# A change to a kernel

A Trainium2 kernel in raw Bass. Each change is traced through the code before it is run; then its result is given, and at the end why.

## The inputs

From the reference program:

~~~python
kernel_name = 'mk_early_fusion_embed_d2_tok_img1024_r4_03e2ab'
~~~

The reference program's inputs, by name, type and shape:

~~~text
x: float32 [16, 256, 256, 1]
x_txt: int32 [16, 32]
L0_tok_Wa: float32 [1024, 1]
L0_tok_ba: float32 [1]
L0_tok_Wd1: float32 [3072, 3]
L0_tok_bd1: float32 [3]
L0_tok_Wd2: float32 [12288, 3]
L0_tok_bd2: float32 [3]
L0_tok_Wd3: float32 [49152, 3]
L0_tok_bd3: float32 [3]
L0_txt_weight: float32 [50257, 256]
L0_txt_lora_A: float32 [50257, 8]
L0_txt_lora_B: float32 [8, 256]
L0_attn_Wq: float32 [256, 1024]
L0_attn_bq: float32 [1024]
L0_attn_Wk: float32 [256, 1024]
L0_attn_bk: float32 [1024]
L0_attn_Wv: float32 [256, 1024]
L0_attn_bv: float32 [1024]
L0_attn_Wo: float32 [1024, 256]
L0_attn_bo: float32 [256]
L0_ffn_g1: float32 [256]
L0_ffn_Wq: float32 [256, 256]
L0_ffn_Wdkv: float32 [256, 128]
L0_ffn_Wuk: float32 [128, 256]
L0_ffn_Wuv: float32 [128, 256]
L0_ffn_Wo: float32 [256, 256]
L0_ffn_g2: float32 [256]
L0_ffn_gate_w: float32 [256, 8]
L0_ffn_w1: float32 [8, 256, 512]
L0_ffn_w2: float32 [8, 512, 256]
L1_attn_U: float32 [256, 32]
L1_ffn_gate_w: float32 [256, 16]
L1_ffn_gate_b: float32 [16]
L1_ffn_ew1: float32 [16, 256, 512]
L1_ffn_ew3: float32 [16, 256, 512]
L1_ffn_ew2: float32 [16, 512, 256]
L1_ffn_sw1: float32 [2, 256, 512]
L1_ffn_sw3: float32 [2, 256, 512]
L1_ffn_sw2: float32 [2, 512, 256]
~~~

## The kernel

This version passes the check below. Parts that the changes do not touch are left out, as marked.

~~~python
from contextlib import ExitStack
import concourse.bass as bass
import numpy as np
from concourse import mybir
ALU = mybir.AluOpType
ACT = mybir.ActivationFunctionType
AX = mybir.AxisListType
F32 = mybir.dt.float32
F32R = mybir.dt.float32r
BF16 = mybir.dt.bfloat16
I32 = mybir.dt.int32
B, IMG, TXT, D = 16, 256, 32, 256
S = IMG + TXT
TR = 96
NJ = S // TR
NT = B * NJ
NTOK = B * S
KD = D // 128
LN_EPS, RMS_EPS = 1e-5, 1e-6
BANK = 512
NEG = -1e30
class Tally:
    def __init__(self, sem, per, ahead=0):
        self.sem, self.per, self.ahead = sem, per, ahead
    def now(self, b, n):
        assert isinstance(b, int) or self.ahead + n > 0
        return b * self.per + (self.ahead + n)
    def before(self, b, n):
        assert self.ahead + n > self.per
        return b * self.per + (self.ahead + n - self.per)
def wait(eng, tally, b, n):
    if isinstance(b, int) and b * tally.per + tally.ahead + n <= 0:
        return
    eng.wait_ge(tally.sem, tally.now(b, n))
class Chain:
    def __init__(self, eng, sem):
        self.eng, self.sem, self.n = eng, sem, 0
# ... lines 38 to 42 left out
    def __init__(self, eng, sem, per, ahead=0):
        self.eng, self.tally, self.n = eng, Tally(sem, per, ahead), 0
# ... lines 45 to 53 left out
def slot(b, j=None):
    return bass.ds(b * NJ, NJ) if j is None else bass.ds(b * NJ + j, 1)
# ... lines 56 to 61 left out
def split_low(dve, to, src, high):
    return dve.tensor_tensor(to, src, high.bitcast(F32), ALU.subtract)
# ... lines 64 to 69 left out
def stage_front(nc, A, keep, sem, sb, pb):
    ident = keep["ident"]
# ... lines 72 to 75 left out
    low = sb("low", [128, 1024], F32)
    high = sb("high", [128, 1024], F32)
# ... lines 78 to 105 left out
    ident_done, same_done = keep["ident_done"], sem("same_done")
# ... lines 107 to 109 left out
    text_done, rows_done, text_stored = sem("text_done"), sem("rows_done"), sem("text_stored")
# ... lines 111 to 113 left out
    with nc.Block() as block:
# ... lines 115 to 181 left out
        def _(dve):
# ... lines 183 to 241 left out
            def synthesise(src, lv, t, dst, cols):
                n = 512 >> 2 * lv
                rows = n // cols
# ... lines 245 to 272 left out
class Heads:
    def __init__(self, nc, sem, sb, pb, name, n_heads, lead, pack, causal, split, use, ring):
        self.nh, self.lead, self.pack, self.causal, self.split, self.use, self.ring = n_heads, lead, pack, causal, split, use, ring
        self.gw = 128 // pack
        self.prob = sb(name + "_prob", [TR, 2, NJ, S], F32)
        self.prob_t = sb(name + "_prob_t", [TR, 2, 2 if split else 1, NJ, S], F32R if split else F32)
        self.neg_max = sb(name + "_neg_max", [TR, 2, NJ], F32)
        self.row_sum = sb(name + "_row_sum", [TR, 2, NJ], F32)
        self.inv_sum = sb(name + "_inv_sum", [TR, 2, NJ], F32)
        self.p_t_all = pb(f"{name}_p_t", [TR, NJ, BANK], F32)
        self.p_t = [self.p_t_all[:, kt] for kt in range(NJ)]
        self.p_o = pb(name + "_p_o", [128, BANK], F32)
        n = n_heads
        self.scored = Tally(sem(name + "_scored"), NJ * n)
        self.max_done = Tally(sem(name + "_max_done"), NJ * n)
        self.exp_done = Tally(sem(name + "_exp_done"), NJ * n)
        self.inv_done = Tally(sem(name + "_inv_done"), n)
        self.scaled = Tally(sem(name + "_scaled"), NJ * n)
        self.turned = Tally(sem(name + "_turned"), n)
        self.na = 1 if split else 2
        self.copied = Tally(sem(name + "_copied"), self.na * n)
        self.copied2 = Tally(sem(name + "_copied2"), n)
        self.weighted = Tally(sem(name + "_weighted"), n)
        self.heads_out = Tally(sem(name + "_heads_out"), n // pack)
# ... lines 297 to 299 left out
        for hd in range(self.nh if isinstance(b, int) else self.lead, self.nh + self.lead):
            step(hd)
    def pe_scores(self, pe, b, hd, claim, q, k, mask=None):
# ... lines 303 to 311 left out
    def pe_turn(self, pe, b, hd, ident):
        wait(pe, self.copied, b, self.na * hd)
        wait(pe, self.copied2, b, hd)
        for j in range(NJ):
            wait(pe, self.scaled, b, NJ * hd + j + 1)
            for kt in range(j + 1 if self.causal else NJ):
                mm = pe.transpose(self.p_t[kt][:, TR * j:TR * j + TR],
                                  self.prob[:, hd % 2, j, TR * kt:TR * kt + TR], ident[0:TR, 0:TR])
        mm.then_inc(self.turned.sem, 1)
# ... lines 321 to 323 left out
        at = self.gw * (hd % self.pack)
        for kt in range(NJ):
# ... lines 326 to 337 left out
    def pe_steps(self, pe, b, claim, q, k, v, ident, mask=None, extra=None, late=None):
# ... lines 339 to 371 left out
        for kt in range(self.na):
# ... lines 373 to 401 left out
    def dve_copy(self, dve, b, hd):
        self.copies(dve, b, hd)
        if self.split:
            wait(dve, self.copied, b, hd + 1)
            split_low(dve, self.prob_t[:, hd % 2, 1], self.p_t_all[:, :, 0:S], self.prob_t[:, hd % 2, 0]).then_inc(self.copied2.sem, 1)
            return
        n0 = 2 * TR if self.causal else 0
        dve.tensor_copy(self.prob_t[:, hd % 2, 0, 2, n0:S], self.p_t[2][:, n0:S]).then_inc(self.copied2.sem, 1)
    def dve_out(self, dve, b, hd, out):
        if hd % self.pack == self.pack - 1:
            to, bias = out(hd // self.pack)
            wait(dve, self.weighted, b, hd + 1)
            if bias is None:
                dve.tensor_copy(to, self.p_o[:, 0:S]).then_inc(self.heads_out.sem, 1)
            else:
                dve.tensor_scalar(to, self.p_o[:, 0:S], bias, None, ALU.add).then_inc(self.heads_out.sem, 1)
# ... lines 418 to 422 left out
    def dve_steps(self, dve, b, out, extra=None, late=None):
        def step(hd):
# ... lines 425 to 430 left out
            self.dve_copy(dve, b, hd)
            if not (isinstance(b, int) and hd == self.nh):
                self.dve_out(dve, b, hd - 1, out)
            if hd in (late or {}):
# ... lines 435 to 448 stand in the diff
        self.t0 = BANK - 5 * TR
        self.col = [0, 3 * TR, 5 * TR]
        self.scored = Tally(sem(name + "_scored"), NJ * n)
        self.max_done = Tally(sem(name + "_max_done"), NJ * n)
# ... lines 453 to 460 stand in the diff
    def steps(self, b, step):
        for hd in range(self.nh if isinstance(b, int) else self.lead, self.nh + self.lead):
            step(hd)
    def place(self, hd, j):
        u = self.use(hd) + (j == 2)
        at = TR if j == 1 else 0
        return self.ring[u % len(self.ring)][0:TR, at:at + TR * (j + 1)]
    def pe_scores(self, pe, b, hd, claim, q, k, mask):
        for j in range(NJ):
            if j != 1:
                claim(pe, b, self.use(hd) + (j == 2))
            to = self.place(hd, j)
            for part in range(2):
# ... lines 474 to 480 stand in the diff
                at = self.t0 + self.col[kt] + TR * (j - kt)
# ... lines 482 to 508 stand in the diff
    def act_exps(self, act, b, hd):
# ... lines 510 to 512 left out
            act.activation(self.prob[:, hd % 2, self.row[j]:self.row[j] + TR * (j + 1)], self.place(hd, j), ACT.Exp,
                           bias=self.neg_max[:, hd % 2, j:j + 1]).then_inc(self.exp_done.sem, 1)
# ... lines 515 to 527 stand in the diff
                self.act_out(act, b, hd - 2)
            self.act_exps(act, b, hd + 1)
# ... lines 530 to 535 left out
    def dve_max(self, dve, b, hd):
        wait(dve, self.exp_done, b, NJ * (hd - 1))
# ... lines 538 to 551 stand in the diff
        def step(hd):
# ... lines 553 to 558 stand in the diff
class Ring:
    def __init__(self, banks, freed):
        self.banks, self.freed = banks, freed
        assert len(freed) % len(banks) == 0
    def bank(self, u):
        return self.banks[u % len(self.banks)]
# ... lines 565 to 573 left out
class Norm:
    def __init__(self, sem, sb, name, ahead):
        self.stats = sb(name + "_stats", [TR, NJ, 6], F32)
        self.mv = sb(name + "_mv", [TR, NJ, 2], F32)
        self.stats_done = Tally(sem(name + "_stats_done"), NJ, ahead * NJ)
        self.stats_seen = sem(name + "_stats_seen")
        self.mv_done = Tally(sem(name + "_mv_done"), NJ, ahead * NJ)
        self.power = Power(sem, sb, name, ahead)
    def dve_stats(self, dve, src, at):
# ... lines 583 to 585 left out
        dve.sem_inc(self.stats_seen, 1)
# ... lines 587 to 595 left out
class Power:
    def __init__(self, sem, sb, name, ahead):
        self.inv = sb(name + "_inv", [TR, NJ], F32)
        self.eps_done = Tally(sem(name + "_eps_done"), 1, ahead)
        self.done = Tally(sem(name + "_inv_done"), 1, ahead)
# ... lines 601 to 613 left out
def stage_attention(nc, A, keep, sem, sb, pb):
    h, ident = keep["h"], keep["ident"]
    NH, HD = 16, 64
    E = NH * HD
    KE = E // 128
# ... lines 619 to 629 left out
    q_t = sb("q_t", [128, 2, 2, 2, S], F32R)
    k_t = sb("k_t", [128, 2, 2, S], F32R)
    v = sb("v", [TR, 2, 2, NJ, 3, HD], F32R)
    o_t = sb("o_t", [128, 2, S], F32)
    raw = sb("raw", [128, 2, E], F32)
    banks = [pb(f"ring{i}", [128, BANK], F32) for i in range(4)]
    LEAD = 2
# ... lines 637 to 642 left out
    for hd in steps:
# ... lines 644 to 648 left out
    def at_use(*what):
        return order.index(what)
    heads = Heads(nc, sem, sb, pb, "attn", NH, LEAD, 2, False, True, lambda hd: at_use("s", hd, 0), banks)
    q_high, q_low = Tally(sem("q_high"), KE), Tally(sem("q_low"), KE)
    k_high, k_low = Tally(sem("k_high"), KE), Tally(sem("k_low"), KE)
    v_high, v_low = Tally(sem("v_high"), KE), Tally(sem("v_low"), KE)
# ... lines 655 to 662 left out
    ring = Ring(banks, freed)
    qk_full, v_full = Tally(sem("qk_full"), 2 * KE), Tally(sem("v_full"), KE)
    out_done = Tally(sem("out_done"), 2 * KE)
# ... lines 666 to 670 left out
    zero = sb("zero_rows", [128, 1, D], F32)
# ... lines 672 to 678 left out
    with nc.Block() as block:
# ... lines 680 to 713 left out
        def _(act):
# ... lines 715 to 725 left out
            def qk_parts(m):
                def parts(act, b):
                    wait(act, qk_full, b, 2 * m + 1)
                    for i in range(2):
                        r = slice(HD * i, HD * i + HD)
                        ins = act.activation(q_t[r, m % 2, i, 0], ring.bank(at_use("q", m))[r, 0:S], ACT.Identity, bias=bq[r, m % KE:m % KE + 1])
# ... lines 732 to 736 left out
            def v_parts(m):
                def parts(act, b):
                    wait(act, v_full, b, m + 1)
                    wait(act, heads.weighted, b, 2 * m - 2)
                    for j in range(NJ):
                        ins = split_high(act, v[:, m % 2, 0, j, 0::2], full_v(m, j))
# ... lines 743 to 754 left out
        def _(pe):
# ... lines 756 to 765 left out
            def project_qk(m):
                def both(pe, b):
# ... lines 768 to 837 left out
        def _(dve):
# ... lines 839 to 849 left out
            def qk_parts(m):
                def parts(dve, b):
                    wait(dve, q_high, b, m + 1)
                    for i in range(2):
                        r = slice(HD * i, HD * i + HD)
                        ins = biased_low(q_t[r, m % 2, i, 1], ring.bank(at_use("q", m))[r, 0:S], bq[r, m % KE:m % KE + 1], q_t[r, m % 2, i, 0])
# ... lines 856 to 877 left out
            def v_parts(m):
                def parts(dve, b):
                    wait(dve, v_high, b, m + 1)
                    for j in range(NJ):
                        ins = split_low(dve, v[:, m % 2, 1, j, 0::2], full_v(m, j), v[:, m % 2, 0, j, 0::2])
                    ins.then_inc(v_low.sem, 1)
                return parts
            def add(m):
                def parts(dve, b):
                    wait(dve, h_done, b, 2 * m)
                    for i, tiles in enumerate(halves):
                        n = tiles.stop - tiles.start
                        wait(dve, out_done, b, 2 * m + i + 1)
                        to = h[:, bass.ds(b * NJ + tiles.start, n)]
                        part = ring.bank(at_use("o", m, i))[0:TR, 0:D * n].rearrange("p (j d) -> p j d", j=n)
                        dve.tensor_tensor(to, part, to, ALU.add).then_inc(h_done.sem, 1)
# ... lines 894 to 905 left out
            with dve.Fori(0, B) as b:
                heads.dve_steps(dve, b, out, extra, late)
def stage_latent(nc, A, keep, sem, sb, pb):
    h, rows, ident, logits = keep["h"], keep["rows"], keep["ident"], keep["logits0"]
# ... lines 910 to 919 stand in the diff
    wdkv = sb("lwdkv", [128, 2, KD, 128], F32R)
    wo = sb("lwo", [128, KD, D], F32)
    low_rows = sb("low_rows", [128, 1], F32)
# ... lines 923 to 927 left out
    ident_b = sb("ident_b", [TR, TR], BF16)
# ... lines 929 to 947 stand in the diff
    LEAD = 8
    R_AT, C_AT = 11, 12
    q_at = {13: KE, 15: KE + 1, 17: KE + 2, 19: KE + 3}
# ... lines 951 to 955 left out
    for hd in range(LEAD, NH + LEAD):
        order += [("s", hd + 1, i) for i in range(2)]
        for n, at in (("q", q_at), ("k", k_at), ("v", v_at)):
# ... lines 959 to 964 left out
        order += [("z", z_at[hd])] if hd in z_at else []
# ... lines 966 to 976 stand in the diff
    logits_done = Tally(sem("logits_done"), 1, 1)
    r_t_high, r_t_done = Tally(sem("r_t_high"), KD, KD), Tally(sem("r_t_done"), KD, KD)
    halves = (slice(0, 2), slice(2, NJ))
    empties = {"q": lambda m: (q_done, m + 1), "k": lambda m: (k_done, m + 1), "v": lambda m: (v_done, m + 1),
               "s": lambda hd, i: (heads.exp_done, NJ * hd + 2 + i), "o": lambda i: (x1_done, 2 + i),
# ... lines 982 to 987 left out
    ring = Ring(banks, freed)
# ... lines 989 to 996 left out
    sq2_done = Tally(sem("sq2_done"), NJ)
# ... lines 998 to 1004 stand in the diff
    w_in, consts, padded = sem("lat_w_in"), sem("lat_consts"), sem("padded")
    weights_high, weights_padded, pool_seen = sem("weights_high"), sem("weights_padded"), sem("pool_seen")
    with nc.Block() as block:
        @block.sync
        def _(sp):
            sp.dma_start(wq0[:, :, :], rows_of(A["L0_ffn_Wq"])).then_inc(w_in, 16)
            sp.dma_start(wdkv0[:, :, :], rows_of(A["L0_ffn_Wdkv"])).then_inc(w_in, 16)
            sp.dma_start(wuk0[:, :], A["L0_ffn_Wuk"]).then_inc(w_in, 16)
            sp.dma_start(wuv0[:, :], A["L0_ffn_Wuv"]).then_inc(w_in, 16)
# ... lines 1014 to 1018 left out
        def _(pool):
            pool.memset(low_of[:, :], -1.0).then_inc(padded, 1)
            pool.wait_ge(padded, 1)
            pool.affine_select(out=low_of[:, :], in_=low_of[:, :], compare_op=ALU.is_ge, fill=0.0, base=-HD,
                               pattern=[[-HP, 4]], channel_multiplier=1).then_inc(padded, 1)
            pool.wait_ge(padded, 2)
            pool.affine_select(out=low_of[:, :], in_=low_of[:, :], compare_op=ALU.is_ge, fill=0.0, base=HP - 1,
                               pattern=[[HP, 4]], channel_multiplier=-1).then_inc(padded, 1)
# ... lines 1027 to 1032 stand in the diff
            pool.affine_select(out=ident_b[:, :], in_=ident_b[:, :], compare_op=ALU.not_equal, fill=1.0, base=0,
                               pattern=[[-1, TR]], channel_multiplier=1).then_inc(consts, 1)
# ... lines 1035 to 1051 stand in the diff
            act.sem_inc(heads.out_done.sem, heads.out_done.ahead)
            def mean_squares(src, to, at, src_done, done):
# ... lines 1054 to 1057 left out
            def t_copies(act, b):
                for k in range(KD):
                    act.wait_ge(turned_t.sem, turned_t.now(b, k + 1))
                    act.activation(t_t[:, k], ring.bank(at_use("t", k))[:, 0:S], ACT.Copy).then_inc(t_t_done.sem, 1)
            def o_copies(act, b):
                for k in range(KD):
                    act.wait_ge(turned_o.sem, turned_o.now(b, k + 1))
                    act.activation(o_t[:, k], ring.bank(at_use("w", k))[:, 0:S], ACT.Copy).then_inc(o_t_done.sem, 1)
# ... lines 1066 to 1070 left out
            def c_part(act, b):
                wait(act, c_full, b, 2)
                split_high(act, c_t[:, 0], ring.bank(at_use("c", 0))[:, 0:S]).then_inc(c_high.sem, 1)
            def k_part(m):
                def part(act, b):
                    wait(act, k_full, b, m + 1)
                    split_high(act, k_t[:, 0, m % KE], ring.bank(at_use("k", m))[:, 0:S]).then_inc(k_high.sem, 1)
# ... lines 1078 to 1080 left out
            for k in range(KD):
                act.activation(wq[:, 0, k], wq0[:, k], ACT.Copy, scale=HD ** -0.5).then_inc(weights_high, 1)
# ... lines 1083 to 1101 left out
        def _(pe):
# ... lines 1103 to 1141 left out
            def project_v(m):
                def project(pe, b):
# ... lines 1144 to 1146 left out
                    for j in range(NJ):
                        mm = matmul3(pe, ring.bank(u)[0:TR, 128 * j:128 * j + 128], parts(c_t, slice(TR * j, TR * j + TR)), parts(wuv, cols),
                                     True, True)
                    mm.then_inc(v_full.sem, 1)
                return project
            def turn_z(g):
# ... lines 1153 to 1159 stand in the diff
                    wait(pe, heads.z_done, b, 2 * k + 2)
                    u = at_use("w", k)
                    ring.claim(pe, b, u)
                    for j in range(NJ):
                        mm = pe.transpose(ring.bank(u)[:, TR * j:TR * j + TR], o_rows[:, j, 128 * k:128 * k + 128], ident[0:TR, 0:TR])
# ... lines 1165 to 1175 left out
            def router(pe, b):
# ... lines 1177 to 1179 left out
                for j in range(NJ):
                    for k in range(KD):
                        mm = pe.matmul(ring.bank(u)[0:TR, NE * j:NE * j + NE], t_t[:, k, TR * j:TR * j + TR], gate[:, k],
                                       start=k == 0, stop=k == KD - 1)
                mm.then_inc(gated.sem, 1)
# ... lines 1185 to 1199 stand in the diff
            turn(xr, xr_done, turned_r, "r", at_first)
            pe.wait_ge(consts, 7)
            pe.wait_ge(weights_padded, 13)
            pe.wait_ge(w_in, 16 * 8)
            project_c(pe, -1)
            wait(pe, c_done, -1, 2)
            for m in range(KE, 2 * KE):
# ... lines 1207 to 1212 stand in the diff
            heads.pe_scores(pe, -1, NH, claim, q(-1), keys, masks)
            heads.pe_steps(pe, -1, claim, q(-1), keys, values(-1), ident, masks, None, {22: turn_z(4)})
            wait(pe, heads.exp_done, -1, NJ * (NH + LEAD + 1))
            extra = {}
            for hd in range(LEAD, NH + LEAD):
# ... lines 1218 to 1222 left out
            late[O_AT] = result
            late[T_AT] = join(lambda pe, b: turn(t_rows, t_done, turned_t, "t", at_now(b), b), late[T_AT])
# ... lines 1225 to 1230 stand in the diff
            dve.sem_inc(logits_done.sem, logits_done.ahead)
            def prepare(tile, row, at):
# ... lines 1233 to 1238 stand in the diff
            def r_low(at):
                for k in range(KD):
                    dve.wait_ge(r_t_high.sem, at(r_t_high, k + 1))
                    dve.scalar_tensor_tensor(out=r_t[:, 1, k], in0=ring.bank(at_use("r", k))[:, 0:S], scalar=g1[:, k:k + 1],
# ... lines 1243 to 1255 stand in the diff
            prepare(lambda j: h[:, j:j + 1], lambda j: rows[:, j:j + 1], at_first)
            prepare2(lambda j: rows[:, j:j + 1], at_first)
            dve.wait_ge(w_in, 16 * 8)
            dve.wait_ge(weights_high, 5)
            for k in range(KD):
                ins = dve.scalar_tensor_tensor(out=wq[:, 1, k], in0=wq0[:, k], scalar=HD ** -0.5, in1=wq[:, 0, k].bitcast(F32),
                                               op0=ALU.mult, op1=ALU.subtract)
            ins.then_inc(weights_padded, 1)
            split_low(dve, wuk[:, 1], wuk0[:, :], wuk[:, 0]).then_inc(weights_padded, 1)
            split_low(dve, wuv[:, 1], wuv0[:, :], wuv[:, 0]).then_inc(weights_padded, 1)
            split_low(dve, wdkv[:, 1], wdkv0[:, :, :], wdkv[:, 0]).then_inc(weights_padded, 1)
            r_low(at_first)
            def c_copy(dve, b):
                wait(dve, c_high, b, 2)
                split_low(dve, c_t[:, 1], ring.bank(at_use("c", 0))[:, 0:S], c_t[:, 0]).then_inc(c_done.sem, 1)
            def q_stack(m):
                def stack(dve, b):
# ... lines 1273 to 1285 stand in the diff
                    wait(dve, k_high, b, m + 1)
                    split_low(dve, k_t[:, 1, m % KE], ring.bank(at_use("k", m))[:, 0:S], k_t[:, 0, m % KE]).then_inc(k_done.sem, 1)
                return copy
            def v_copy(m):
# ... lines 1290 to 1298 stand in the diff
                    i, n = j // 2, j % 2
                    dve.wait_ge(out_full.sem, out_full.now(b, i + 1))
                    to = rows[:, slot(b, j)]
                    dve.tensor_tensor(to, ring.bank(at_use("o", i))[0:TR, D * n:D * n + D].unsqueeze(1), to, ALU.add).then_inc(x1_done.sem, 1)
            def routed_rows(dve, b):
                dve.wait_ge(rms2.done.sem, rms2.done.now(b, 1))
                for j in range(NJ):
                    dve.scalar_tensor_tensor(out=t_rows[:, j:j + 1], in0=rows[:, slot(b, j)], scalar=rms2.inv[:, j:j + 1],
                                             in1=g2[:, :].unsqueeze(1), op0=ALU.mult, op1=ALU.mult).then_inc(t_done.sem, 1)
# ... lines 1308 to 1339 left out
class Routing:
    def __init__(self, sem, sb, pb, name, n_experts, slots):
        self.ne = n_experts
        shape = [TR, NT, n_experts]
        self.work = sb(name + "_work", shape, F32)
        self.pick = sb(name + "_pick", shape, F32)
        self.first = sb(name + "_first", shape, F32)
        self.second = sb(name + "_second", shape, F32)
        self.top = sb(name + "_top", [TR, 2, NT], F32)
        self.best = sb(name + "_best", [TR, NT], F32)
        self.mask = sb(name + "_mask", shape, F32)
        self.place = sb(name + "_place", shape, F32)
        self.total = sb(name + "_total", [128, NT, n_experts], F32)
        self.until = sb(name + "_until", [128, NT, n_experts], F32)
        self.rank = sb(name + "_rank", [TR, n_experts], F32)
        self.tri = sb(name + "_tri", [TR, TR], F32)
        self.ones = sb(name + "_ones", [128, 128], F32)
        self.slot_f = sb(name + "_slot_f", [TR, 2, NT], F32)
        self.slot = slots
        half = NT // 2 if NT * n_experts > BANK else NT
        self.halves = [slice(a, a + half) for a in range(0, NT, half)]
        self.p_before = [pb(f"{name}_p_before{i}", [128, BANK], F32) for i in range(len(self.halves))]
        self.p_total = [pb(f"{name}_p_total{i}", [128, BANK], F32) for i in range(len(self.halves))]
        self.consts = sem(name + "_consts")
        self.mask_ready, self.counted = sem(name + "_mask_ready"), sem(name + "_counted")
        self.n_counts = 0
# ... lines 1366 to 1376 left out
        for i, (src, to) in enumerate(((scores, self.first), (self.work[:, :, :], self.second))):
# ... lines 1378 to 1388 left out
        for i, part in enumerate(self.halves):
# ... lines 1390 to 1397 left out
        for i, part in enumerate(self.halves):
# ... lines 1399 to 1405 left out
        for i, part in enumerate(self.halves):
# ... lines 1407 to 1413 left out
class Experts:
    def __init__(self, nc, sem, sb, pb, name, tile_rows, turns, per_set, gated, fixed=False, n_raw=2, n_x=2):
        self.r, self.n, self.turns, self.per_set, self.gated, self.fixed = tile_rows, 3 * tile_rows, turns, per_set, gated, fixed
        self.ct = f = 2 * per_set
        self.n_x = n_x
        r, n = self.r, self.n
        self.x = sb(name + "_x", [r, n_x, 3, D], F32)
        self.x_t = sb(name + "_x_t", [128, 2, 2, KD, n], F32R)
        shapes = [[KD, 512], [KD, 512], [4, D]] if gated else [[KD, 512], [4, D]]
        self.pieces = range(len(shapes))
        sets = 1 if fixed else 2
        self.w = [sb(f"{name}_w{p}", [128, sets, 2, *shape], F32R) for p, shape in enumerate(shapes)]
        self.raw = [sb(f"{name}_raw{i}", [128, 1024], F32) for i in range(n_raw)]
        self.act = sb(name + "_act", [128, 2, n], F32)
        self.hid_a = sb(name + "_hid_a", [128, 2, 2, 2, n], F32R)
        self.hid_b = sb(name + "_hid_b", [128, 2, 2, n], F32R)
        self.y = sb(name + "_y", [r, 2, 3, D], F32) if not fixed else None
        self.p_x = [pb(f"{name}_p_x{k}", [128, BANK], F32) for k in range(2)]
        self.p_g = [pb(f"{name}_p_g{k}", [128, BANK], F32) for k in range(2)]
        self.p_u = [pb(f"{name}_p_u{k}", [128, BANK], F32) for k in range(2)] if gated else None
        self.p_y = [pb(f"{name}_p_y{k}", [128, BANK], F32) for k in range(2)]
        self.x_in = [Tally(sem(f"{name}_x_in{u}"), 16 * f // n_x) for u in range(n_x)]
        self.y_out = [Tally(sem(f"{name}_y_out{u}"), 16 * f // 2, 1) for u in range(2)]
        self.raw_in = [[Tally(sem(f"{name}_raw_in{p}_{u}"), 16) for u in range(2)] for p in self.pieces]
        self.w_high = [Tally(sem(f"{name}_w_high{p}"), 2) for p in self.pieces]
        self.w_low = [Tally(sem(f"{name}_w_low{p}"), 2, 2) for p in self.pieces]
        self.turned = Tally(sem(name + "_turned"), f, 2)
        self.x_high = Tally(sem(name + "_x_high"), 2 * f)
        self.x_low = Tally(sem(name + "_x_low"), 2 * f, 2)
        self.up_full = Tally(sem(name + "_up_full"), 4 * f, 4 * f)
        self.act_done = Tally(sem(name + "_act_done"), 4 * f, 4)
        self.prod_done = Tally(sem(name + "_prod_done"), 4 * f, 4)
        self.hid_high = Tally(sem(name + "_hid_high"), 4 * f, 4)
        self.hid_low = Tally(sem(name + "_hid_low"), 4 * f, 4)
        self.y_full = Tally(sem(name + "_y_full"), 3 * f, 3 * f)
        self.y_done = Tally(sem(name + "_y_done"), 3 * f, 3)
# ... lines 1450 to 1496 left out
        before = len(self.pieces) * s + p - len(self.raw)
# ... lines 1498 to 1506 left out
    def pe_turn(self, pe, b, i, ident):
        u = i % self.n_x
        pe.wait_ge(self.x_in[u].sem, self.x_in[u].now(b, 16 * (i // self.n_x + 1)))
        pe.wait_ge(self.x_low.sem, self.x_low.now(b, 2 * i))
        for k in range(KD):
            for j in range(3):
                mm = pe.transpose(self.p_x[k][:, self.r * j:self.r * (j + 1)], self.x[:, u, j, 128 * k:128 * k + 128], ident[0:self.r, 0:self.r])
        mm.then_inc(self.turned.sem, 1)
# ... lines 1515 to 1533 left out
        for p, to in ((0, self.p_g), (1, self.p_u)) if self.gated else ((0, self.p_g),):
# ... lines 1535 to 1552 left out
    def dve_up(self, dve, b, i, c, low=True):
        high = self.hid(i, 0, c)
# ... lines 1555 to 1573 left out
        at = slice(self.r * j, self.r * (j + 1))
# ... lines 1575 to 1620 left out
        for low in (False, True):
# ... lines 1622 to 1687 left out
        ahead = self.n_x + 1
        for i in range(ahead):
            self.x_load(sp, 0, i, x_of(0, i))
        whole = self.turns - 1 - (ahead > self.ct)
# ... lines 1692 to 1713 left out
    def __init__(self, sem, sb, name, slots, weight, ahead, bufs=1):
        self.g = sb(name + "_g", [TR, bufs, 2, NJ, D], F32)
        self.slots, self.weight, self.bufs = slots, weight, bufs
        self.here = [Tally(sem(f"{name}_here{u}"), 16 * 2 * NJ, 16 * 2 * NJ * ahead) for u in range(bufs)]
        self.added = Tally(sem(name + "_added"), 2 * NJ, 2 * NJ * ahead)
# ... lines 1719 to 1737 left out
def stage_experts0(nc, A, keep, sem, sb, pb):
    rows, ident, logits = keep["rows"], keep["ident"], keep["logits0"]
    NE, R = 8, 128
# ... lines 1741 to 1862 left out
def stage_distance(nc, A, keep, sem, sb, pb):
    h, rows, ident, logits = keep["h"], keep["rows"], keep["ident"], keep["logits1"]
    R, NE = 32, 16
# ... lines 1866 to 1869 left out
    zero = sb("zero5", [TR, NJ, D], F32)
# ... lines 1871 to 1874 left out
    q_t = sb("dq_t", [3 * R, S], F32)
    k_t = sb("dk_t", [3 * R, S], F32)
    prob = sb("dprob", [TR, NJ, S], F32)
    prob_t = sb("dprob_t", [TR, NJ, S], F32)
    neg_max = sb("dneg_max", [TR, NJ], F32)
    row_sum = sb("drow_sum", [TR, NJ], F32)
    inv_sum = sb("dinv_sum", [TR, NJ], F32)
    p_s = [pb(f"dp_s{j}", [TR, BANK], F32) for j in range(NJ)]
    p_t = [pb(f"dp_t{j}", [TR, BANK], F32) for j in range(NJ)]
# ... lines 1884 to 1893 left out
    inv_done, h_done = Tally(sem("dinv_done"), 1), Tally(sem("dh_done"), NJ)
# ... lines 1895 to 1897 left out
    w_in, consts, pool_seen = sem("dist_w_in"), sem("dist_consts"), sem("dpool_seen")
# ... lines 1899 to 2082 left out
def shared_expert(nc, A, keep, sem, e, pool_work, slots=None, weight=None):
    h, rows, ident = keep["h"], keep["rows"], keep["ident"]
    with ExitStack() as inner:
        sb = lambda name, shape, dt: inner.enter_context(nc.sbuf_tensor(name, shape, dt))
        pb = lambda name, shape, dt: inner.enter_context(nc.psum_tensor(name, shape, dt))
# ... lines 2088 to 2130 left out
def stage_experts1(nc, A, keep, sem, sb, pb):
    rows, ident, logits = keep["rows"], keep["ident"], keep["logits1"]
    xs, ys = keep["xs"], keep["ys"]
    NE, R = 16, 120
# ... lines 2135 to 2261 left out
    with ExitStack() as inner:
# ... lines 2263 to 2265 left out
        with nc.Block() as block:
# ... lines 2267 to 2273 left out
            def _(pool):
                with pool.Fori(0, ex.turns) as b:
                    for s in range(2):
                        for p, name in enumerate(("ew1", "ew3", "ew2")):
                            ex.raw_free(pool, b, s, p)
                            pool.sem_inc(rseen, 1)
# ... lines 2280 to 2294 left out
    shared_expert(nc, A, keep, sem, 1, None, gather_slot, weight)
STAGES = (stage_front, stage_attention, stage_latent, stage_experts0, stage_distance, stage_experts1)
def build(nc, A, out):
    with ExitStack() as whole:
        def sem(name):
            return whole.enter_context(nc.semaphore(name))
        def big(name):
            return whole.enter_context(nc.sbuf_tensor(name, [TR, NT + NJ, D], F32))
# ... lines 2303 to 2309 stand in the diff
            "h0": nc.dram_tensor("h0", [NTOK, D], F32).ap(),
# ... lines 2311 to 2313 left out
        }
# ... lines 2315 to 2320 stand in the diff
                stage_sems = []
# ... lines 2322 to 2324 left out
                sb = lambda name, shape, dt: here.enter_context(nc.sbuf_tensor(name, shape, dt))
                pb = lambda name, shape, dt: here.enter_context(nc.psum_tensor(name, shape, dt))
                stage(nc, A, keep, stage_sem, sb, pb)
# ... lines 2328 to 2335 left out
def by_partition(w):
    e, rows, n = w.shape
    return w.reshape(e, rows // 128, 128, n).transpose(0, 2, 1, 3)
def doubled_heads(w):
    rows, n = w.shape
# ... lines 2341 to 2343 left out
def kernel(**inputs):
# ... lines 2345 to 2348 left out
    for name in _INS:
# ... lines 2350 to 2352 left out
        A[name] = nc.dram_tensor(f"in_{name}", a.shape, mybir.dt.from_np(a.dtype), kind="ExternalInput").ap()
# ... lines 2354 to 2356 left out
~~~

## The check

Each version is built for the chip and then run in the instruction-level simulator with its race detector on. The run must end, and the outputs must be finite and agree with the reference within bounds. A version can fail by a data race, a semaphore race, a deadlock, NaN or inf, wrong values, a read of memory that it has not written, or a refusal by the build. The simulator fills memory that was never written with NaN and refuses most reads of bytes that still belong to an earlier tile.

## Change 1, to the kernel above

~~~diff
--- before.py
+++ after.py
@@ -435,14 +435,15 @@
                 late[hd](dve, b)
         self.steps(b, step)
 class CausalHeads:
-    def __init__(self, sem, sb, pb, name, n_heads, lead, width, use, ring):
-        self.nh, self.lead, self.hw, self.use, self.ring = n_heads, lead, width, use, ring
+    def __init__(self, sem, sb, pb, name, n_heads, lead, dim, use, ring):
+        self.nh, self.lead, self.hd, self.use, self.ring = n_heads, lead, dim, use, ring
         n = n_heads
         self.prob = sb(name + "_prob", [TR, 2, 2 * S], F32)
-        self.prob_t = sb(name + "_prob_t", [TR, 2, 2 * S], F32)
+        self.prob_t = sb(name + "_prob_t", [TR, 2, 2, 2 * S], F32R)
         self.row = [0, TR, 3 * TR]
         self.neg_max = sb(name + "_neg_max", [TR, 2, NJ], F32)
-        self.o_g = sb(name + "_o_g", [128, 2, S], F32)
+        self.o_g = sb(name + "_o_g", [128, 4, S], F32)
+        self.rows = 72
         self.inv_sum = sb(name + "_inv_sum", [TR, 2, NJ, 4, 1], F32)
         self.p_t = pb(f"{name}_p_t", [TR, 2 * BANK], F32)
         self.p_o = [pb(f"{name}_p_o{i}", [128, BANK], F32) for i in range(2)]
@@ -453,8 +454,9 @@
         self.exp_done = Tally(sem(name + "_exp_done"), NJ * n)
         self.turned = Tally(sem(name + "_turned"), n)
         self.copied = Tally(sem(name + "_copied"), n)
+        self.copied2 = Tally(sem(name + "_copied2"), n)
         self.weighted = Tally(sem(name + "_weighted"), n)
-        self.out_done = Tally(sem(name + "_out_done"), n // 4, 2)
+        self.out_done = Tally(sem(name + "_out_done"), n // 2, 2)
         self.turned_z = Tally(sem(name + "_turned_z"), n // 4, 2)
         self.inv_done = Tally(sem(name + "_inv_done"), n // 4)
         self.z_done = Tally(sem(name + "_z_done"), n // 4, 2)
@@ -474,7 +476,7 @@
                 pe.matmul(to, q(hd, j), k(hd, part, TR * (j + 1)), start=part == 0, stop=False)
             pe.matmul(to[:, TR * j:TR * j + TR], mask[0], mask[1], start=False, stop=True).then_inc(self.scored.sem, 1)
     def pe_turn(self, pe, b, hd, ident):
-        wait(pe, self.copied, b, hd)
+        wait(pe, self.copied2, b, hd)
         for j in range(NJ):
             wait(pe, self.exp_done, b, NJ * hd + j + 1)
             for kt in range(j + 1):
@@ -482,27 +484,32 @@
                 mm = pe.transpose(self.p_t[:, at:at + TR], self.prob[:, hd % 2, self.row[j] + TR * kt:self.row[j] + TR * kt + TR], ident[0:TR, 0:TR])
         mm.then_inc(self.turned.sem, 1)
     def pe_values(self, pe, b, hd, v):
-        g, at = hd // 4, self.hw * (hd % 4)
-        if hd % 4 == 0:
+        g = hd // 2
+        if hd % 2 == 0:
             wait(pe, self.out_done, b, g - 1)
-        wait(pe, self.copied, b, hd + 1)
+        wait(pe, self.copied2, b, hd + 1)
         for kt in range(NJ):
-            mm = pe.matmul(self.p_o[g % 2][at:at + self.hw, TR * kt:S], v(hd, kt), self.prob_t[:, hd % 2, self.col[kt]:self.col[kt] + S - TR * kt],
-                           start=kt == 0, stop=kt == NJ - 1)
+            for part in range(2):
+                mm = pe.matmul(self.p_o[g % 2][0:self.rows, TR * kt:S], v(hd, kt),
+                               self.prob_t[:, hd % 2, part, self.col[kt]:self.col[kt] + S - TR * kt],
+                               start=kt == 0 and part == 0 and hd % 2 == 0, stop=kt == NJ - 1 and part == 1 and hd % 2 == 1)
         mm.then_inc(self.weighted.sem, 1)
-    def pe_turn_z(self, pe, b, g, bank, ident):
-        wait(pe, self.out_done, b, g + 1)
-        for j in range(NJ):
-            mm = pe.transpose(bank[0:TR, 128 * j:128 * j + 128], self.o_g[:, g % 2, TR * j:TR * j + TR], ident[:, :])
+    def pe_join(self, pe, b, z, bank, both):
+        w = 2 * (self.hd + 1)
+        wait(pe, self.out_done, b, 2 * z + 2)
+        for g in range(2 * z, 2 * z + 2):
+            for j in range(NJ):
+                at = w * (2 * j + g % 2)
+                mm = pe.matmul(bank[0:TR, at:at + w], self.o_g[0:self.rows, g % 4, TR * j:TR * j + TR], both[:, :, :], start=True, stop=True)
         mm.then_inc(self.turned_z.sem, 1)
     def pe_steps(self, pe, b, claim, q, k, v, ident, mask, extra=None, late=None):
         def step(hd):
             self.pe_scores(pe, b, hd + 1, claim, q, k, mask)
             if hd in (extra or {}):
                 extra[hd](pe, b)
+            self.pe_turn(pe, b, hd, ident)
             if not (isinstance(b, int) and hd == self.nh):
                 self.pe_values(pe, b, hd - 1, v)
-            self.pe_turn(pe, b, hd, ident)
             if hd in (late or {}):
                 late[hd](pe, b)
         self.steps(b, step)
@@ -515,13 +522,13 @@
     def act_copy(self, act, b, hd):
         wait(act, self.turned, b, hd + 1)
         wait(act, self.weighted, b, hd - 1)
-        act.activation(self.prob_t[:, hd % 2], self.p_t[:, self.t0:self.t0 + 2 * S], ACT.Copy).then_inc(self.copied.sem, 1)
+        act.activation(self.prob_t[:, hd % 2, 0], self.p_t[:, self.t0:self.t0 + 2 * S], ACT.Copy).then_inc(self.copied.sem, 1)
     def act_out(self, act, b, hd):
-        if hd % 4 == 3:
-            g = hd // 4
+        if hd % 2 == 1:
+            g = hd // 2
             wait(act, self.weighted, b, hd + 1)
-            wait(act, self.turned_z, b, g - 1)
-            act.activation(self.o_g[:, g % 2], self.p_o[g % 2][:, 0:S], ACT.Copy).then_inc(self.out_done.sem, 1)
+            wait(act, self.turned_z, b, g // 2 - 1)
+            act.activation(self.o_g[0:self.rows, g % 4], self.p_o[g % 2][0:self.rows, 0:S], ACT.Copy).then_inc(self.out_done.sem, 1)
     def act_steps(self, act, b, extra=None, late=None):
         def step(hd):
             if not (isinstance(b, int) and hd < self.nh + 2):
@@ -538,14 +545,17 @@
         for j in range(NJ):
             wait(dve, self.scored, b, NJ * hd + max(j + 1, 2))
             dve.tensor_reduce(self.neg_max[:, hd % 2, j:j + 1], self.place(hd, j), AX.X, ALU.max, negate=True).then_inc(self.max_done.sem, 1)
-    def dve_divide(self, dve, b, g, bank, to):
-        z = bank[0:TR, 0:NJ * 128].rearrange("p (j h d) -> p j h d", j=NJ, d=self.hw)
-        w = self.hw // 2
-        inv = self.inv_sum[:, g % 2]
-        wait(dve, self.turned_z, b, g + 1)
-        dve.reciprocal(inv, z[:, :, :, w:w + 1]).then_inc(self.inv_done.sem, 1)
-        wait(dve, self.inv_done, b, g + 1)
-        dve.tensor_tensor(to, z[:, :, :, 0:w], inv.to_broadcast([TR, NJ, 4, w]), ALU.mult).then_inc(self.z_done.sem, 1)
+    def dve_copy(self, dve, b, hd):
+        wait(dve, self.copied, b, hd + 1)
+        split_low(dve, self.prob_t[:, hd % 2, 1], self.p_t[:, self.t0:self.t0 + 2 * S], self.prob_t[:, hd % 2, 0]).then_inc(self.copied2.sem, 1)
+    def dve_divide(self, dve, b, z, bank, to):
+        w = self.hd
+        out = bank[0:TR, 0:NJ * 4 * (w + 1)].rearrange("p (j h d) -> p j h d", j=NJ, d=w + 1)
+        inv = self.inv_sum[:, z % 2]
+        wait(dve, self.turned_z, b, z + 1)
+        dve.reciprocal(inv, out[:, :, :, w:w + 1]).then_inc(self.inv_done.sem, 1)
+        wait(dve, self.inv_done, b, z + 1)
+        dve.tensor_tensor(to, out[:, :, :, 0:w], inv.to_broadcast([TR, NJ, 4, w]), ALU.mult).then_inc(self.z_done.sem, 1)
     def dve_first(self, dve):
         self.dve_max(dve, -1, self.nh)
     def dve_steps(self, dve, b, extra=None, late=None):
@@ -553,6 +563,7 @@
             self.dve_max(dve, b, hd + 1)
             if hd in (extra or {}):
                 extra[hd](dve, b)
+            self.dve_copy(dve, b, hd)
             if hd in (late or {}):
                 late[hd](dve, b)
         self.steps(b, step)
@@ -910,10 +921,6 @@
     NH, HD, HP = 16, 16, 32
     KE = NH * HP // 128
     NE = 8
-    wq0 = sb("lwq0", [128, KD, 2 * D], F32)
-    wuk0 = sb("lwuk0", [128, 2 * D], F32)
-    wuv0 = sb("lwuv0", [128, D], F32)
-    wdkv0 = sb("lwdkv0", [128, KD, 128], F32)
     wq = sb("lwq", [128, 2, KD, 2 * D], F32R)
     wuk = sb("lwuk", [128, 2, 2 * D], F32R)
     wuv = sb("lwuv", [128, 2, D], F32R)
@@ -929,19 +936,21 @@
     minus_half = sb("minus_half3", [TR, NJ], F32)
     ln_eps = sb("ln_eps3", [TR, NJ], F32)
     rms_eps = sb("rms_eps3", [TR, NJ], F32)
-    zero = sb("zero", [TR, NJ, D], F32)
+    zero = sb("zero", [TR, 1, D], F32)
     squares = sb("squares", [TR, NJ, D], F32)
     mean_sq = sb("mean_sq", [TR, NJ], F32)
     mean_sq2 = sb("mean_sq2", [TR, NJ], F32)
     xr = sb("xr", [TR, NJ, D], F32)
-    t_rows = sb("t_rows", [TR, NJ, D], F32)
+    t_rows = xr
     r_t = sb("r_t", [128, 2, KD, S], F32R)
     t_t = sb("t_t", [128, KD, S], F32)
     c_t = sb("c_t", [128, 2, S], F32R)
-    q_high = sb("lq_high", [128, S], F32R)
+    HV = 36
+    q_mix = sb("lq_mix", [128, 2, S], F32R)
+    both = sb("both_parts", [2 * HV, 2, HD + 1], F32)
     q_t = sb("lq_t", [128, NH, S], F32R)
     k_t = sb("lk_t", [128, 2, KE, S], F32R)
-    v = sb("lv", [TR, NJ, NH, HP], F32)
+    v = sb("lv", [TR, NJ, NH, 2 * HV], F32R)
     o_rows = sb("lo_rows", [TR, NJ, D], F32)
     o_t = sb("lo_t", [128, KD, S], F32)
     banks = [pb(f"lring{i}", [128, BANK], F32) for i in range(4)]
@@ -966,11 +975,18 @@
         order += [("g", 0)] if hd == G_AT else []
     def at_use(*what):
         return order.index(what)
-    heads = CausalHeads(sem, sb, pb, "lat", NH, LEAD, HP, lambda hd: at_use("s", hd, 0), banks)
+    heads = CausalHeads(sem, sb, pb, "lat", NH, LEAD, HD, lambda hd: at_use("s", hd, 0), banks)
+    flat = lambda tile: tile.rearrange("p a s -> p (a s)")
+    wq0 = flat(heads.o_g[:, :, :])[:, 0:KD * 2 * D].rearrange("p (k n) -> p k n", k=KD)
+    wuk0 = flat(o_t[:, :, :])[:, 0:2 * D]
+    wuv0 = flat(t_t[:, :, :])[:, 0:D]
+    wdkv0 = flat(t_t[:, :, :])[:, D:2 * D].rearrange("p (k n) -> p k n", k=KD)
     c_high, k_high = Tally(sem("lc_high"), 1), Tally(sem("lk_high"), KE)
     c_done, q_done, k_done, v_done = (Tally(sem("l" + n), per) for n, per in
                                       (("c_done", 1), ("q_done", KE), ("k_done", KE), ("v_done", 2)))
     q_rounded = Tally(sem("q_rounded"), KE)
+    q_stacked = [Tally(sem(f"q_stacked{i}"), 64 * KE // 2) for i in range(2)]
+    v_high = Tally(sem("lv_high"), 2)
     o_t_done = Tally(sem("lo_t_done"), KD)
     x1_done = Tally(sem("x1_done"), NJ, NJ)
     t_t_done = Tally(sem("t_t_done"), KD, KD)
@@ -998,7 +1014,7 @@
     xr_done = Tally(sem("xr_done"), NJ, NJ)
     t_done = Tally(sem("t_done"), NJ)
     h_done = Tally(sem("lh_done"), 1)
-    rows_done = Tally(sem("lrows_done"), 1)
+    rows_done = Tally(sem("lrows_done"), 1, 1)
     norm = Norm(sem, sb, "ln2", ahead=1)
     rms1 = Power(sem, sb, "rms1", ahead=1)
     rms2 = Power(sem, sb, "rms2", ahead=0)
@@ -1027,6 +1043,7 @@
             for t, x in ((minus_half, -0.5), (ln_eps, LN_EPS), (rms_eps, RMS_EPS), (mask, 0.0), (ident_b, 0.0)):
                 pool.memset(t[:, :], x).then_inc(consts, 1)
             pool.wait_ge(weights_padded, 1)
+            pool.sem_inc(rows_done.sem, rows_done.ahead)
             pool.wait_ge(consts, 5)
             pool.affine_select(out=mask[:, :], in_=mask[:, :], compare_op=ALU.is_ge, fill=NEG, base=0,
                                pattern=[[-1, TR]], channel_multiplier=1).then_inc(consts, 1)
@@ -1035,17 +1052,27 @@
             def prepare(at):
                 norm.pool_inverse(pool, ln_eps, minus_half, at)
                 rms1.pool_inverse(pool, mean_sq[:, :], sq_done, rms_eps, minus_half, at)
+            def stack_q(b, m):
+                wait(pool, q_done, b, m + 1)
+                pool.sem_inc(pool_seen, 1)
+                for i in range(4):
+                    r = slice(HP * i, HP * i + HP)
+                    pool.dma_start(q_t[r, 4 * (m % KE) + i], q_mix[r, m % 2]).then_inc(q_stacked[m % 2].sem, 16)
             prepare(at_first)
+            for m in range(KE, 2 * KE):
+                stack_q(-1, m)
             with pool.Fori(0, B) as b:
                 prepare(at_turn(b))
+                for hd in range(LEAD, NH + LEAD):
+                    if hd in q_at:
+                        stack_q(b, q_at[hd])
                 rms2.pool_inverse(pool, mean_sq2[:, :], sq2_done, rms_eps, minus_half, at_now(b))
-                pool.wait_ge(x1_done.sem, x1_done.now(b, NJ))
+                pool.wait_ge(t_done.sem, t_done.now(b, NJ))
                 pool.sem_inc(pool_seen, 1)
                 pool.tensor_tensor(h[:, slot(b)], h[:, slot(b)], rows[:, slot(b)], ALU.add).then_inc(h_done.sem, 1)
                 pool.wait_ge(h_done.sem, h_done.now(b, 1))
-                pool.wait_ge(t_done.sem, t_done.now(b, NJ))
                 pool.sem_inc(pool_seen, 1)
-                pool.tensor_tensor(rows[:, slot(b)], t_rows[:, :, :], zero[:, :, :], ALU.add).then_inc(rows_done.sem, 1)
+                pool.tensor_tensor(rows[:, slot(b)], t_rows[:, :, :], zero[:, :, :].to_broadcast([TR, NJ, D]), ALU.add).then_inc(rows_done.sem, 1)
         @block.scalar
         def _(act):
             act.sem_inc(t_t_done.sem, t_t_done.ahead)
@@ -1153,7 +1180,7 @@
                 def turn_group(pe, b):
                     u = at_use("z", g)
                     claim(pe, b, u)
-                    heads.pe_turn_z(pe, b, g, ring.bank(u), ident)
+                    heads.pe_join(pe, b, g, ring.bank(u), both)
                 return turn_group
             def turn_o(pe, b):
                 for k in range(KD):
@@ -1185,15 +1212,18 @@
             def q(b):
                 def part(hd, j):
                     if j == 0 and hd % 4 == 0:
-                        wait(pe, q_done, b, hd // 4 + 1)
+                        m = hd // 4
+                        wait(pe, q_stacked[m % 2], b, 64 * (m // 2 + 1))
                         wait(pe, k_done, b, hd // 4 + 1)
                     return q_t[:, hd % NH, TR * j:TR * j + TR]
                 return part
+            v_flat = v[:, :, :, :].rearrange("p j h d -> p j (h d)")
             def values(b):
                 def part(hd, kt):
                     if hd % 8 == 0 and kt == 0:
                         wait(pe, v_done, b, hd // 8 + 1)
-                    return v[:, kt, hd % NH]
+                    first = HV * (2 * (hd % NH) - hd % 2)
+                    return v_flat[:, kt, first:first + 2 * HV]
                 return part
             keys = lambda hd, part, n: k_t[:, part, hd % NH // 4, 0:n]
             masks = (ident_b[:, :], mask[:, :])
@@ -1207,6 +1237,7 @@
                 for project, done in ((project_q, q_done), (project_k, k_done)):
                     project(m)(pe, -1)
                     wait(pe, done, -1, m + 1)
+                wait(pe, q_stacked[m % 2], -1, 64 * (m // 2 + 1))
             for m in range(2, 4):
                 project_v(m)(pe, -1)
                 wait(pe, v_done, -1, m + 1)
@@ -1225,6 +1256,7 @@
             late[G_AT] = router
             with pe.Fori(0, B) as b:
                 heads.pe_steps(pe, b, ring.claim, q(b), keys, values(b), ident, masks, extra, late)
+            pe.matmul(heads.p_o[1][0:heads.rows, 0:S], v_flat[:, 0, 0:heads.rows], heads.prob_t[:, 0, 0, 0:S], start=False, stop=True)
         @block.vector
         def _(dve):
             dve.sem_inc(x1_done.sem, x1_done.ahead)
@@ -1233,6 +1265,7 @@
                 norm.dve_stats(dve, tile, at)
                 norm.dve_apply(dve, tile, row, at, xn_done)
             def prepare2(row, at):
+                dve.wait_ge(rows_done.sem, at(rows_done, 0))
                 dve.wait_ge(rms1.done.sem, at(rms1.done, 1))
                 for j in range(NJ):
                     dve.tensor_scalar(xr[:, j:j + 1], row(j), rms1.inv[:, j:j + 1], None, ALU.mult).then_inc(xr_done.sem, 1)
@@ -1243,13 +1276,18 @@
                                              in1=r_t[:, 0, k].bitcast(F32), op0=ALU.mult, op1=ALU.subtract).then_inc(r_t_done.sem, 1)
             dve.memset(zero[:, :, :], 0.0).then_inc(weights_padded, 1)
             dve.wait_ge(weights_padded, 1)
-            dve.memset(t_t[:, 0:1], 0.0).then_inc(weights_padded, 1)
-            dve.wait_ge(weights_padded, 2)
-            for hd in range(0, NH, 4):
-                dve.tensor_copy(q_t[:, hd:hd + 4], t_t[:, 0:1].to_broadcast([128, 4, S])).then_inc(weights_padded, 1)
-            dve.memset(v[:, :, :, :], 0.0).then_inc(weights_padded, 1)
-            dve.wait_ge(weights_padded, 7)
-            dve.memset(v[:, :, :, HD:HD + 1], 1.0).then_inc(weights_padded, 1)
+            dve.wait_ge(keep["ident_done"], 2)
+            q_blocks = q_t[:, :, :].rearrange("p h s -> p (h s)").rearrange("p (n s) -> p n s", s=TR)
+            for n in range(0, NH * NJ, 12):
+                dve.tensor_scalar(q_blocks[:, n:n + 12], ident[:, 0:TR].unsqueeze(1).to_broadcast([128, 12, TR]), 0.0, None, ALU.mult)\
+                   .then_inc(weights_padded, 1)
+            dve.tensor_scalar(v[:, :, :, 2 * HD], zero[:, :, 0:NH].to_broadcast([TR, NJ, NH]), 1.0, None, ALU.add).then_inc(weights_padded, 1)
+            for j in range(NJ):
+                ins = dve.tensor_copy(v[:, j, :, 2 * HD + 1:2 * HV], zero[:, :, 0:2 * HV - 2 * HD - 1].to_broadcast([TR, NH, 2 * HV - 2 * HD - 1]))
+            ins.then_inc(weights_padded, 1)
+            halves_of = ident[0:2 * HV, 0:2 * HV].rearrange("p (h n) -> p h n", h=2)
+            dve.tensor_tensor(both[:, :, 0:HD], halves_of[:, :, 0:HD], halves_of[:, :, HD:2 * HD], ALU.add)
+            dve.tensor_copy(both[:, :, HD:HD + 1], halves_of[:, :, 2 * HD:2 * HD + 1]).then_inc(weights_padded, 1)
             dve.wait_ge(padded, 3)
             dve.tensor_reduce(low_rows[:, :], low_of[:, :], AX.X, ALU.add).then_inc(weights_padded, 1)
             dve.sem_inc(heads.z_done.sem, heads.z_done.ahead)
@@ -1273,13 +1311,12 @@
                     wait(dve, q_full, b, m + 1)
                     wait(dve, q_done, b, m)
                     full = ring.bank(at_use("q", m))
-                    dve.tensor_copy(q_high[:, :], full[:, 0:S]).then_inc(q_rounded.sem, 1)
+                    mix = q_mix[:, m % 2]
+                    wait(dve, q_stacked[m % 2], b, 64 * (m // 2))
+                    dve.tensor_copy(mix, full[:, 0:S]).then_inc(q_rounded.sem, 1)
                     wait(dve, q_rounded, b, m + 1)
-                    for i in range(4):
-                        r = slice(HP * i, HP * i + HP)
-                        ins = dve.scalar_tensor_tensor(out=q_t[r, 4 * (m % KE) + i], in0=q_high[r, :].bitcast(F32), scalar=low_rows[r, :],
-                                                       in1=full[r, 0:S], op0=ALU.mult, op1=ALU.add)
-                    ins.then_inc(q_done.sem, 1)
+                    dve.scalar_tensor_tensor(out=mix, in0=mix.bitcast(F32), scalar=low_rows[:, :],
+                                             in1=full[:, 0:S], op0=ALU.mult, op1=ALU.add).then_inc(q_done.sem, 1)
                 return stack
             def k_copy(m):
                 def copy(dve, b):
@@ -1290,9 +1327,11 @@
                 def copy(dve, b):
                     wait(dve, v_full, b, m + 1)
                     n = NH // 2
-                    dve.tensor_copy(v[:, :, n * (m % 2):n * (m % 2) + n, 0:HD],
-                                    ring.bank(at_use("v", m))[0:TR, 0:NJ * 128].rearrange("p (j h d) -> p j h d", j=NJ, d=HD))\
-                       .then_inc(v_done.sem, 1)
+                    full = ring.bank(at_use("v", m))[0:TR, 0:NJ * 128].rearrange("p (j h d) -> p j h d", j=NJ, d=HD)
+                    high, low = (v[:, :, n * (m % 2):n * (m % 2) + n, HD * part:HD * part + HD] for part in range(2))
+                    dve.tensor_copy(high, full).then_inc(v_high.sem, 1)
+                    wait(dve, v_high, b, m + 1)
+                    split_low(dve, low, full, high).then_inc(v_done.sem, 1)
                 return copy
             def add(dve, b):
                 for j in range(NJ):
@@ -2303,7 +2342,6 @@
         keep = {
             "ident": whole.enter_context(nc.sbuf_tensor("ident", [128, 128], F32)),
             "logits0": whole.enter_context(nc.sbuf_tensor("logits0", [TR, NT + NJ, 8], F32)),
-            "logits1": whole.enter_context(nc.sbuf_tensor("logits1", [TR, NT + NJ, 16], F32)),
             "slots0": whole.enter_context(nc.sbuf_tensor("slots0", [TR, 2, NT], I32)),
             "weight0": whole.enter_context(nc.sbuf_tensor("weight0", [TR, 2, NT + NJ], F32)),
             "ident_done": sem("ident_done"),
@@ -2315,6 +2353,8 @@
         for stage in STAGES:
             if stage is stage_attention:
                 keep["h"] = big("h")
+            if stage is stage_distance:
+                keep["logits1"] = whole.enter_context(nc.sbuf_tensor("logits1", [TR, NT + NJ, 16], F32))
             if stage is stage_latent:
                 keep["rows"] = big("rows")
             with ExitStack() as here:
~~~

### Trace

1. The hunks, in order.
- `CausalHeads.__init__`: `prob_t` becomes [96,2,2,576] F32R, `o_g` [128,4,288]. `rows`=72 and `copied2` are new; `out_done` counts 8 per turn.
- `pe_turn` and `pe_values`: they wait on `copied2`. Two heads accumulate in `p_o[g % 2][0:72]` over two parts.
- `pe_join` replaces `pe_turn_z`. `pe_steps` turns before it weighs.
- `act_copy`, `act_out`, `dve_divide` are adapted; `dve_copy` is new.
- `stage_latent`: raw weights alias `o_g`, `o_t`, `t_t`; `t_rows = xr`; `q_mix`, `both`, wider `v`, `q_stacked`, `v_high`, `rows_done` ahead 1.
- Pool: `stack_q` DMAs, an initial `rows_done` increment, moved waits.
- PE: new `q` waits, `v_flat` windows, a closing matmul.
- DVE: new initialisation, q stack and v copy.
- `build`: `logits1` is allocated later.

2. Value windows. A head has 72 columns: high 0:16, low 16:32, one at 32, zeros 33:72. `first = HV * (2 * (hd % NH) - hd % 2)` is 0 for head 0, 36 for head 1, 144 for head 2. Head 1 takes columns 36..71 of head 0 (zeros), then its own first 36. Even heads fill rows 0..35, odd heads rows 36..71, and the other half gains exact zeros. Head 15 starts at 36*29=1044 and ends at 1116 of 1152. The window stays inside and every column is written.

3. `both`. `halves_of` gives `ident[p, 36h+d] + ident[p, 36h+16+d]` and column 16 is `ident[p, 36h+32]`. The join adds high and low and passes the sum. `at = 34*(2j + g%2)` runs 0,34,68,102,136,170, ending at 204 = 3*4*17, as `dve_divide` rearranges it. Both matmul operands are F32 with 72 contraction rows. The moving operand is three-dimensional with 34 elements against a flat output of 34; the counts agree.

4. Does accumulation survive across heads? `start` is true only for kt 0, part 0, even hd, and that write covers all 288 columns; later writes are subranges. No other `first_mm` falls in that bank between the two heads, since `pe_scores`, joins and turns use the ring and `p_t`. The Trainium skill's PSUM page says a matmul without `first_mm` adds where the bit is set, so the chain adds. In the loop the values are heads 7..22: head 22 opens g=11, bank 1, and head 7 of the next turn is g=3, bank 1. After the last turn bank 1 is open, and the added matmul on `p_o[1]` closes it. It reads `prob_t` slot 0, last written for head 22 and already waited through `copied2`; nothing copies head 24. Its `v` window is head 0, already covered by `v_done` at value head 16.

5. `out_done` counts. Starting at 2, the prologue's `act_out` covers heads 17, 19, 21, giving 5. `pe_values` g=10 at b=-1 needs -8+2+9=3, which is group 8 done. At b=0, g=3 yields 6 = 0+2+4. Eight increments per turn match per=8. `pe_join` 4 waits for 4, which is groups 8 and 9. `act_out` slot g%4 waits `turned_z` g//2-1, so join z-2 has read it.

6. Does the new PE order deadlock? Turn(hd) needs `copied2` hd, the copy of hd-1; DVE makes that copy in its step hd-1 after ACT. ACT copy(hd) needs `turned` hd+1 and `weighted` hd-1, that is values(hd-2), from PE step hd-1. Values(hd-1) needs `copied2` hd, already met. At b=-1, hd=16, the threshold is 0 and is skipped. No cycle appears. The two-bank `p_t` read by ACT and DVE is serial, since `dve_copy` waits `copied`, and PE waits `copied2` before rewriting.

7. q path. `q_stacked` per is 64*4/2=128. Prologue m=4: DVE threshold 0, PE -128+192=64; m=6: 64 and 128. At b=0 head 12 (m=3) waits 128 on slot 1, reached by m=5 and m=7; m=4 waits 192. Four DMAs share one semaphore, and the DMA page warns that mixed counts mislead. Here only full multiples of 64 are awaited, and DVE waits `64 * (m // 2)` before refilling that `q_mix` half, so a later batch cannot contribute early. F32R on both sides from Pool is the queue that may cast. Could a DMA overwrite `q_t` under a score read? Slots 12..15 are scored at steps 11..14 and m=7 is projected at 19; `q_full` follows those reads on PE, then `q_done`, then Pool. Slots 0..3 were scored in the previous turn.

8. Pool order. `rms2.pool_inverse` now follows the stack for step 19. If `T_AT` were below 19 this would be a cycle. `T_AT` is left out, but group 3 ends with head 15, whose output is copied at step 17, and turn-o and the projection follow. PE's step-19 q projection needs none of that work unless these land earlier; the printed lines show no cycle.

9. `t_rows = xr`. DVE writes `t_rows` after `rms2.done`, which follows `out_full`, after PE's turn of `xr` at step 11. The next `prepare2` waits `rows_done`: b+1, counting the initial 1, so Pool's read is finished; at first the threshold is 0 by either natural reading of `at_first`. PE's read by turn t is ordered through the router and its logits copy, whose lines are left out. Pool's removed `x1_done` wait is covered by `t_done`, a later increment of the same DVE stream.

10. Aliased weights. `wq0` needs 1024 of 1152 floats, `wuk0` 512 of 576, `wuv0` and `wdkv0` 512 of 576. The old `t_t` memset is gone. DVE's last reads precede `weights_padded` 13, which PE awaits before anything leads to writes of `o_g`, `o_t`, `t_t`. The count: 1 + 4 (48 blocks by 12) + 1 + 1 + 1 + 1 + 4 = 13.

11. v and initialisation. `zero` is awaited before its reads; `ident*0` gives finite zeros in all of `q_t`. `v_copy` waits `v_high` before `split_low`. In `q_stack` the in-place update is element-aligned and takes one PSUM input.

12. Space. Removed: 8192 (weights) + 2048 (`zero`) + 3072 + 3264 (`logits1`) = 16576 bytes. Added: 1152 + 4608 + 2304 + 7680 + 136 = 15880. The latent stage shrinks by 696. `logits1` exists before `stage_distance` reads the key.

13. Weighing. No fault was established. The riskiest new access is the DVE write of `xr` while the earlier `t_rows` may still be read; `dve.wait_ge(rows_done.sem, at(rows_done, 0))` closes it for Pool, and the PE side rests on unprinted logits lines. Next come the shared `q_stacked` increments, closed by the wait before refilling `mix`. The forecast is that the version passes.

Verdict before the run: it passes the check (chance of passing: 77 in 100).

### Result

The version passed the check. It also gave the right result on a Trainium2 chip.

## Why change 1 passed

A near version failed with a data race:

~~~text
PsumBankConflict: PSUM bank conflict (core 0): PE WRITE(lat_p_o0) and the earlier Activation READ(lat_p_o0) both use PSUM bank 6, partitions 0-31, and nothing orders them: the earlier instruction is Activation instruction #4126 and engine PE is only synchronized with Activation instructions through #4125.
Prior Instruction I-3947 : ACT Activation wait:S[lat_turned_z]>=R[Activation_tmp_3783] out=[dt.float32@lat_o_g_set+576:[[1152, 72], [1, 288]]] in=[dt.float32@lat_p_o0_set:[[512, 72], [1, 288]], 0, 1, 0] func=ActivationFunctionType.Copy  update:S[lat_out_done]++1
[cut]
~~~

From that version to this one:

~~~diff
--- before.py
+++ after.py
@@ -1257,5 +1257,5 @@
             with pe.Fori(0, B) as b:
                 heads.pe_steps(pe, b, ring.claim, q(b), keys, values(b), ident, masks, extra, late)
-            pe.matmul(heads.p_o[0][0:heads.rows, 0:S], v_flat[:, 0, 0:heads.rows], heads.prob_t[:, 0, 0, 0:S], start=False, stop=True)
+            pe.matmul(heads.p_o[1][0:heads.rows, 0:S], v_flat[:, 0, 0:heads.rows], heads.prob_t[:, 0, 0, 0:S], start=False, stop=True)
         @block.vector
         def _(dve):
~~~

The easiest place to break is the matmul added after the PE loop, because it writes a `p_o` bank that Activation also reads. In the last turn `act_out` reads group 9 (head 19) from `p_o[1]` and group 10 (head 21) from `p_o[0]`. PE's last value step is head 22, so g=11. Its `wait(pe, self.out_done, b, g - 1)` asks for 10 above the turn's base of 2, which group 9's increment supplies. That read of `p_o[1]` is therefore over before head 22 and the closing matmul write the bank, and no later Activation read of it follows. The last join, z=4, also asks only for `2 * z + 2` = 10.

The near version wrote `p_o[0]`, where no printed PE wait covers group 10's read. Its message names this pair: a PE write against an Activation read of `lat_p_o0`, into `lat_o_g_set+576`. 576/288 is slot 2, and 10 % 4 = 2. PE was synchronised through #4125, and the read is #4126.

The rule comes from the message and from the PSUM page: two engines on one bank and quadrant must be ordered. The index change also ends the group that head 22 left open in `p_o[1]`, since `stop` needs an odd head.

The trace in hindsight. The forecast was right, but the decisive ordering was not closed. Step 4 puts the closing matmul in the right bank and checks its operands and the open group. It never asks whether Activation still reads that bank. Step 5 holds the needed counts (the value wait on g-1, group 9 reached by 10) but does not apply them after the loop. Step 13 names the `xr` overwrite as the riskiest access instead.

The byte sums (16576, 15880, 696), the 13 increments and the 204 columns recount correctly.

Step 8 rested on the unprinted `T_AT`. Step 9 rested on unprinted logits lines and on a guess about `at_first`. The pass shows that no deadlock or race arose there in the run.

To carry over. When a matmul is added after a loop over alternating PSUM banks, list each bank's last reader on another engine and check that the writing engine has waited for that exact read. The wait for a count of g-1 covers groups only through g-2, the last earlier user of the same bank as g: here, with g=11, group 9 and not group 10.
